# A change to a kernel

A Trainium2 kernel in raw Bass. Each change is traced through the code before it is run; then its result is given, and at the end why.

## The inputs

From the reference program:

~~~python
kernel_name = 'mk_xattn_seq_d1_seqx_r4_a8b0ba'
_drawn_inputs = setup_inputs
def setup_inputs(seed: int=0):
    np.random.seed(seed)
    _w = jnp.asarray
    def _rec_inputs():
        import jax
        import jax.numpy as jnp
        _rk = jax.random.key(seed)
        x = -0.0003929 + 0.9999 * jax.random.normal(jax.random.fold_in(_rk, 1), (1, 2048, 256), jnp.float32)
        _lenS = 2048 - jax.random.randint(jax.random.fold_in(_rk, 7), (1,), 0, max(1, 2048 // 4) + 1, jnp.int32)
        _lenS2 = 1601 - jax.random.randint(jax.random.fold_in(_rk, 8), (1,), 0, max(1, 1601 // 4) + 1, jnp.int32)
        _ctx_1024P = jax.random.normal(jax.random.fold_in(_rk, 11), (1, 16, 256), jnp.float32)
        _ctx_1024c = jax.random.dirichlet(jax.random.fold_in(_rk, 511), 0.3 * jnp.ones((16,), jnp.float32), (1, 1601))
        _ctx_1024t = jnp.einsum('bsk,bkd->bsd', _ctx_1024c, _ctx_1024P)
        _ctx_1024t = _ctx_1024t * jax.lax.rsqrt(jnp.mean(jnp.square(_ctx_1024t)) + 1e-12) * 0.953939
        ctx_1024 = 0.000227908 + 0.99994 * (_ctx_1024t + 0.3 * jax.random.normal(jax.random.fold_in(_rk, 611), (1, 1601, 256), jnp.float32))
        itok_BxS_0_255 = jax.random.randint(jax.random.fold_in(_rk, 12), (1, 2048), 0, 64, jnp.int32)
        return (x, ctx_1024, itok_BxS_0_255)
    x, ctx_1024, itok_BxS_0_255 = _rec_inputs()
    def _L0_xattn_setup():
        import jax, jax.numpy as jnp
        import numpy as np
        import math
        EPS_RMS = 1.1920929e-07
        EPS_DEN = 1e-06
        def rmsnorm(x, gamma):
            ms = jnp.mean(x * x, axis=-1, keepdims=True)
            return x * jax.lax.rsqrt(ms + EPS_RMS) * gamma
        key = jax.random.key(seed)
        ks = jax.random.split(key, 8)
        B, T, K, D = (4, 1024, 64, 256)
        x_tokens = jax.random.normal(ks[0], (B, T, D), dtype=jnp.float32)
        ctx = jax.random.normal(ks[1], (B, K, D), dtype=jnp.float32)
        idx = jnp.sort(jax.random.randint(ks[2], (B, T), 0, K), axis=-1)
        s = 1.0 / math.sqrt(D)
        Wq = jax.random.normal(ks[3], (D, D), dtype=jnp.float32) * s
        Wk = jax.random.normal(ks[4], (D, D), dtype=jnp.float32) * s
        Wv = jax.random.normal(ks[5], (D, D), dtype=jnp.float32) * s
        Wo = jax.random.normal(ks[6], (D, D), dtype=jnp.float32) * s
        return {'x_tokens': x_tokens, 'ctx': ctx, 'ctx_index_per_token': idx, 'gamma_q': jnp.ones((D,), jnp.float32), 'gamma_kv': jnp.ones((D,), jnp.float32), 'Wq': Wq, 'Wk': Wk, 'Wv': Wv, 'Wo': Wo}
    _L0_xattn_all = _L0_xattn_setup()
    _L0_xattn_in = {k: v for k, v in _L0_xattn_all.items() if k in ('gamma_q', 'gamma_kv', 'Wq', 'Wk', 'Wv', 'Wo')}
    del _L0_xattn_all
    return {'x': x, 'ctx_1024': ctx_1024, 'itok_BxS_0_255': itok_BxS_0_255, 'L0_xattn_gamma_q': _L0_xattn_in['gamma_q'], 'L0_xattn_gamma_kv': _L0_xattn_in['gamma_kv'], 'L0_xattn_Wq': _L0_xattn_in['Wq'], 'L0_xattn_Wk': _L0_xattn_in['Wk'], 'L0_xattn_Wv': _L0_xattn_in['Wv'], 'L0_xattn_Wo': _L0_xattn_in['Wo']}
def setup_inputs(seed=0):
    import zlib
    import numpy as np
    out = dict(_drawn_inputs(seed))
    spreads = {'L0_xattn_gamma_q': (1.0, 0.2), 'L0_xattn_gamma_kv': (1.0, 0.2)}
    factors = {}
    for name, (base, spread) in spreads.items():
        noise = np.random.default_rng([zlib.crc32(name.encode()), seed]).standard_normal(out[name].shape)
        drawn = base * np.exp(spread * noise) if base else spread * noise
        out[name] = jnp.asarray(drawn.astype(out[name].dtype))
    for name, factor in factors.items():
        out[name] = (out[name] * factor).astype(out[name].dtype)
    return out
~~~

## The kernel

This version passes the check below. Parts that the changes do not touch are left out, as marked.

~~~python
from contextlib import ExitStack
import numpy as np
import concourse.bass as bass
from concourse import mybir
F32 = mybir.dt.float32
F32R = mybir.dt.float32r
BF16 = mybir.dt.bfloat16
I32 = mybir.dt.int32
ALU = mybir.AluOpType
ACT = mybir.ActivationFunctionType
AX_X = mybir.AxisListType.X
P = 128
# ... lines 13 to 21 left out
def local_attention(nc, x, x_t, ctx, ctx_t, index_row, index_cols, wq_t, wkv_t, wo_t, y):
    T, D = x.shape
    HD = D // HEADS
    C = D // P
    PAIR = 2 * P
    PAIRS = T // PAIR
    LAST = PAIRS - 1
    ND = NEIGHBOURS * D
    G = 2 * ND
# ... lines 31 to 33 left out
    ROW = HALF + 2
# ... lines 35 to 40 left out
    FIRST = 2 * PAIR
    EARLY = 4 * PAIR
    with ExitStack() as stack:
        def sb(name, shape, dt=F32):
            return stack.enter_context(nc.sbuf_tensor(name, shape, dt))
        def sem(name):
            return stack.enter_context(nc.semaphore(name))
# ... lines 48 to 53 left out
        index_all = sb("index_all", [P, T], I32)
# ... lines 55 to 57 left out
        key_off_centre = sb("key_off_centre", [P, 1])
        reach_part = sb("reach_part", [REACH, 1])
        reach_max = sb("reach_max", [1, 1])
        beyond = sb("beyond", [1, 1], I32)
# ... lines 62 to 64 left out
        cx_g = sb("cx_g", [P, C, ROW])
        table = sb("table", [P, 2, ND], F32R)
# ... lines 67 to 70 left out
        rescale = sb("rescale", [ROW, 1])
        xs = sb("xs", [P, T // P, D])
# ... lines 73 to 76 left out
        onehot = sb("onehot", [P, T], F32R)
# ... lines 78 to 87 left out
        o_t = sb("o_t", [P, 2, C, PAIR])
        y_sb = sb("y_sb", [P, 2, 2, D])
        shift = sb("shift", [ROW, 2, NEIGHBOURS, P], F32R)
        scaled_v = wv[0:ROW, 1, 0:D]
        rows = sb("rows", [ROW, 2, D], F32R)
        far_cx_t = sb("far_cx_t", [P, C, ROW])
        far_cx_g = prod[:, 0:C * ROW].rearrange("p (c v) -> p c v", c=C)
        far_table = sb("far_table", [P, 2, ND], F32R)
        far_rescale = sb("far_rescale", [ROW, 1])
        far_key = sb("far_key", [P, 1])
# ... lines 98 to 103 stand in the diff
        ps_k = stack.enter_context(nc.psum_tensor("ps_k", [P, G], F32))
        ps_v = stack.enter_context(nc.psum_tensor("ps_v", [P, G], F32))
        ps_qy = stack.enter_context(nc.psum_tensor("ps_qy", [P, 2, D], F32))
        ps_t = stack.enter_context(nc.psum_tensor("ps_t", [P, C, PAIR], F32))
        key_sums = ps_t[0:ROW, 1, 0:1]
        second_q = ps_t[:, 1]
        centre = (ps_k[0:ROW, 0:D], ps_t[0:ROW, 0])
# ... lines 111 to 116 stand in the diff
        in_q = sem("in_q")
        in_o = sem("in_o")
# ... lines 119 to 126 left out
        key_ready = sem("key_ready")
# ... lines 128 to 130 left out
        max_ready = sem("max_ready")
        beyond_ready = sem("beyond_ready")
        wq_ready = sem("wq_ready")
        cx_g_ready = sem("cx_g_ready")
# ... lines 135 to 140 left out
        rescale_ready = sem("rescale_ready")
        k_table = dict(projected=sem("k_projected"), rounded=sem("k_rounded"), split=sem("k_split"),
                       shifted=sem("k_shifted"), ready=sem("k_table_ready"))
        scaled_v_ready = sem("scaled_v_ready")
        v_table = dict(projected=sem("v_projected"), rounded=sem("v_rounded"), split=sem("v_split"),
                       shifted=sem("v_shifted"), ready=sem("v_table_ready"))
        far_v_table = dict(projected=sem("far_v_projected"), rounded=sem("far_v_rounded"), split=sem("far_v_split"),
                           shifted=sem("far_v_shifted"), ready=sem("far_v_table_ready"))
# ... lines 149 to 154 stand in the diff
        first_k_picked = sem("first_k_picked")
        first_multiplied = sem("first_multiplied")
        q_ready = sem("q_ready")
# ... lines 158 to 161 left out
        multiplied = sem("multiplied")
# ... lines 163 to 178 left out
        late_v_weighed = sem("late_v_weighed")
        late_half_summed = sem("late_half_summed")
        late_summed = sem("late_summed")
        late_turned = sem("late_turned")
        late_turned_copied = sem("late_turned_copied")
        late_y_ready = sem("late_y_ready")
        late_finished = sem("late_finished")
# ... lines 186 to 203 left out
        WARM_UPS = 11
        def wait_for(eng, semaphore, value):
# ... lines 206 to 224 stand in the diff
        @block.sync
        def _(sp):
            def load_x_t(part):
                at = slice(X_T_CUTS[part] * PAIR, X_T_CUTS[part + 1] * PAIR)
                to = X_T_CUTS[part] % X_T_HELD * PAIR
                sp.dma_start(xt[:, :, to:to + at.stop - at.start], x_t_tiles[:, :, at]).then_inc(in_x_t[part], 16)
            def load_x(part):
                n = T // P // X_PARTS
                sp.dma_start(xs[:, part * n:(part + 1) * n], x_tiles[:, part * n:(part + 1) * n]).then_inc(in_x[part], 16)
            def store(p):
                sp.wait_ge(finished, p + 1)
                sp.dma_start(y_tiles[:, 2 * p:2 * p + 2], xs[:, 2 * p:2 * p + 2]).then_inc(stored, 16)
            sp.dma_start(gammas_cx_t[:, 1], ctx_t_tiles[:, 1, 0:2 + ROW]).then_inc(in_cx_t[1], 16)
            sp.dma_start(wkv[:, :, 0:D], wkv_t_tiles[:, :, 0:D]).then_inc(in_k, 16)
# ... lines 239 to 247 stand in the diff
            sp.dma_start(wo[:], wo_t.rearrange("(c p) n -> p c n", p=P)).then_inc(in_o, 16)
            load_x(2)
            load_x(3)
            sp.wait_ge(beyond_ready, 1)
            is_beyond = sp.value_load(beyond[0:1, 0:1], min_val=0, max_val=1)
            with sp.If(is_beyond > 0):
                sp.dma_start(index_all[:, 0:FIRST], index_row[:, 0:FIRST].broadcast_to([P, FIRST])).then_inc(in_index_first, 16)
                with sp.Fori(1, BLOCKS) as b:
                    sp.wait_ge(cx_g_ready, b * C)
                    sp.wait_ge(cx_squared, b)
# ... lines 258 to 269 stand in the diff
            act.dma_start(gammas_cx_t[:, 0], ctx_t_tiles[:, 0, 0:2 + ROW]).then_inc(in_cx_t[0], 16)
            act.dma_start(index_part[:], index_cols.rearrange("(a b) c -> a (b c)", a=REACH)).then_inc(in_index_part, 16)
            def scale_context(to, columns):
                for c in range(1, C, 2):
                    nc.scalar.activation(to[:, c], columns[:, c], ACT.Copy, scale=gkv[:, c]).then_inc(cx_g_ready, 1)
# ... lines 275 to 280 left out
            def round_rows(kv, scale, steps, n):
                act.wait_ge(steps["projected"], n + 1)
                nc.scalar.activation(rows[:, 0], centre[kv], ACT.Copy, scale=scale[:]).then_inc(steps["rounded"], 1)
            def fill_table(to, kv, steps, n, blocks):
                for j in blocks:
                    act.wait_ge(steps["shifted"], n * NEIGHBOURS + j + 1)
                    nc.scalar.activation(to[:, kv, j * D:(j + 1) * D], shifted[j], ACT.Copy).then_inc(steps["ready"], 1)
            act.wait_ge(ones_ready, 1)
            nc.scalar.activation(ones_root[:], ones[:, 0:1], ACT.Sqrt)
            for c in range(C):
                act.wait_ge(in_cx_t[c], 16)
            square_context(cx_t, 0)
            scale_context(cx_g, cx_t)
            row_roots(0)
# ... lines 295 to 305 stand in the diff
                    square_context(far_cx_t[:], b)
                    scale_context(far_cx_g, far_cx_t)
                    row_roots(b)
                    act.wait_ge(rescale_ready, b + 1)
                    round_rows(0, far_rescale, k_table, b)
                    fill_table(far_table, 0, k_table, b, (0, 2))
                    round_rows(1, far_rescale, far_v_table, b - 1)
                    fill_table(far_table, 1, far_v_table, b - 1, (0, 2))
            def squares(p):
                act.wait_ge(in_x[p * X_PARTS // PAIRS], 16)
                for n in (2 * p, 2 * p + 1):
                    wait_for(act, bound_ready, n)
                    nc.scalar.activation(x_sq[:], xs[:, n], ACT.Square, scale=SQUARE_SCALE,
                                         accum_out=bound[:, n:n + 1]).then_inc(bound_ready, 1)
            def copy_q(p):
                act.wait_ge(q_ready, p + 1)
                wait_for(act, multiplied, p - Q_HELD + 1)
                nc.scalar.activation(q[:, p % Q_HELD], ps_qy[:], ACT.Copy).then_inc(q_copied, 1)
            def copy_turned(p):
                act.wait_ge(turned, p + 1)
                wait_for(act, y_ready, p - 1)
                nc.scalar.activation(o_t[:, p % 2], ps_t[:], ACT.Copy).then_inc(turned_copied, 1)
            def copy_y(p):
                act.wait_ge(y_ready, p + 1)
                wait_for(act, finished, p - 1)
                nc.scalar.activation(y_sb[:, p % 2], ps_qy[:], ACT.Copy).then_inc(y_copied, 1)
            def weigh(p):
                act.wait_ge(scored, p + 1)
                wait_for(act, weighed, p)
                nc.scalar.activation(positive[:], score[:, p % 2], ACT.Relu).then_inc(clipped, 1)
# ... lines 336 to 389 stand in the diff
        def _(dve):
            def scale_context(to, columns):
                for c in range(0, C, 2):
                    nc.vector.tensor_scalar(to[:, c], columns[:, c], gkv[:, c], None, ALU.mult).then_inc(cx_g_ready, 1)
            def take_mean(n):
                dve.wait_ge(cx_summed, n + 1)
                nc.vector.tensor_scalar(mean_4th[:], key_sums, 0.25 / D, 0.25 * EPS_RMS, ALU.mult, ALU.add).then_inc(mean_ready, 1)
            def invert_norm(to, n):
                dve.wait_ge(half_root_ready, n + 1)
                nc.vector.scalar_tensor_tensor(out=double[:], in0=half_root[:], scalar=half_root[:], in1=mean_4th[:],
                                               op0=ALU.mult, op1=ALU.add).then_inc(double_ready, 1)
                dve.wait_ge(double_ready, n + 1)
                nc.vector.reciprocal(double_inv[:], double[:]).then_inc(double_inv_ready, 1)
                dve.wait_ge(double_inv_ready, n + 1)
                nc.vector.tensor_tensor(to[:], double_inv[:], half_root[:], ALU.mult).then_inc(rescale_ready, 1)
            def split_rows(kv, scale, steps, n):
                dve.wait_ge(steps["rounded"], n + 1)
                nc.vector.scalar_tensor_tensor(out=rows[:, 1], in0=centre[kv], scalar=scale[:],
                                               in1=rows[:, 0].bitcast(F32), op0=ALU.mult,
                                               op1=ALU.subtract).then_inc(steps["split"], 1)
            def fill_table(to, kv, steps, n):
                dve.wait_ge(steps["shifted"], n * NEIGHBOURS + 2)
                nc.vector.tensor_copy(to[:, kv, D:2 * D], shifted[1]).then_inc(steps["ready"], 1)
            nc.vector.memset(shift[:].bitcast(F32), 0.0).then_inc(shift_zero, 1)
            dve.wait_ge(in_cx_t[0], 16)
            scale_context(cx_g, cx_t)
            dve.wait_ge(in_index_part, 16)
            nc.vector.tensor_scalar(off_centre[:], index_part[:], -(HALF - 1) / 2, None, ALU.add).then_inc(off_centre_ready, 1)
            dve.wait_ge(off_centre_ready, 1)
# ... lines 419 to 441 stand in the diff
                nc.vector.tensor_copy(far_key[:], key[:]).then_inc(far_key_ready, 1)
                dve.wait_ge(far_cleared, 2)
                dve.wait_ge(far_key_ready, 1)
                dve.wait_ge(k_table["ready"], NEIGHBOURS)
                nc.vector.memset(far_start[:], 0.0).then_inc(far_added, 1)
                with dve.Fori(1, BLOCKS) as b:
                    dve.wait_ge(far_in, b * FAR_LOADS)
                    scale_context(far_cx_g, far_cx_t)
                    nc.vector.tensor_scalar(far_key[:], far_key[:], float(HALF), None, ALU.add).then_inc(far_key_ready, 1)
                    dve.wait_ge(far_key_ready, b + 1)
                    take_mean(b)
                    invert_norm(far_rescale, b)
                    dve.wait_ge(rescale_ready, b + 1)
                    split_rows(0, far_rescale, k_table, b)
                    fill_table(far_table, 0, k_table, b)
                    split_rows(1, far_rescale, far_v_table, b - 1)
                    fill_table(far_table, 1, far_v_table, b - 1)
                    with dve.Fori(0, PAIRS) as p:
# ... lines 460 to 463 left out
                        nc.vector.scalar_tensor_tensor(out=far_index, in0=pair_index, scalar=KEYS + 1.0,
                                                       in1=far_alias, op0=ALU.min, op1=ALU.add).then_inc(far_index_ready, 1)
                        dve.wait_ge(far_index_ready, (b - 1) * PAIRS + p + 1)
                        nc.vector.tensor_scalar(far_onehot[:], far_index, far_key[:, 0:1], None,
                                                ALU.is_equal).then_inc(far_onehot_ready, 1)
# ... lines 469 to 490 left out
            def multiply_keys(p):
                join_far_keys(p)
                dve.wait_ge(k_picked, p + 1)
                dve.wait_ge(q_copied, p + 1)
                wait_for(dve, scored, p)
                nc.vector.tensor_tensor(prod[:].rearrange(by_pair, a=2, j=NEIGHBOURS),
                                        ps_k[:].rearrange(by_pair, a=2, j=NEIGHBOURS),
                                        q[:, p % Q_HELD].unsqueeze(2).to_broadcast([P, 2, NEIGHBOURS, D]),
                                        ALU.mult).then_inc(multiplied, 1)
# ... lines 500 to 509 left out
            def sum_weights(p):
                dve.wait_ge(weighed, p + 1)
                wait_for(dve, bounded, 2 * p)
                nc.vector.tensor_reduce(total[:].rearrange("p (a h) -> p a h", a=2),
                                        weight[:, p % 2].rearrange("p (a j h) -> p a h j", a=2, j=NEIGHBOURS), AX_X,
                                        ALU.add).then_inc(totalled, 1)
            def invert_total(p):
                dve.wait_ge(bounded, 2 * p + 2)
                wait_for(dve, normalised, p)
                nc.vector.reciprocal(inverse[:], total_b[:]).then_inc(inverted, 1)
# ... lines 520 to 530 left out
            def weigh_pair(p):
                weigh_values(p).then_inc(v_weighed, 1)
            def weigh_late(p, a):
                weigh_values(p, a, a + 1).then_inc(late_v_weighed, 1)
            join_first(0, first_k_picked)
            dve.wait_ge(first_k_picked, 1)
            dve.wait_ge(first_q_copied, 1)
            multiply_first(0).then_inc(first_multiplied, 1)
# ... lines 539 to 541 left out
            multiply_first(1).then_inc(multiplied, 1)
            dve.wait_ge(first_multiplied, 1)
            sum_heads(0)
            multiply_keys(1)
            sum_weights(0)
# ... lines 547 to 579 stand in the diff
            weigh_late(6, 0)
            invert_total(7)
# ... lines 582 to 591 stand in the diff
            nc.gpsimd.memset(ident[:], 0.0).then_inc(ident_zero, 1)
            pool.wait_ge(ident_zero, 1)
# ... lines 594 to 604 left out
            pool.wait_ge(key_ready, 1)
            nc.gpsimd.iota(key[HALF:P], [[0, 1]], base=0, channel_multiplier=1,
# ... lines 607 to 615 stand in the diff
                pool.wait_ge(inverted, p + 1)
                wait_for(pool, v_weighed, p - 1)
                nc.gpsimd.tensor_tensor(weight_n[:, p % 2].rearrange("p (a j h) -> p a j h", a=2, j=NEIGHBOURS),
                                        weight[:, p % 2].rearrange("p (a j h) -> p a j h", a=2, j=NEIGHBOURS),
                                        inverse[:].rearrange("p (a h) -> p a h", a=2).unsqueeze(2).to_broadcast([P, 2, NEIGHBOURS, HEADS]),
                                        ALU.mult).then_inc(normalised, 1)
            def add_eps(p):
                pool.wait_ge(bound_ready, 2 * p + 2)
                at = slice(2 * p, 2 * p + 2)
                nc.gpsimd.tensor_scalar(bound_eps[:, at], bound[:, at], 1.0, BOUND * EPS_RMS, ALU.mult,
                                        ALU.add).then_inc(eps_added, 1)
# ... lines 627 to 634 left out
            def sum_two(p):
                pool.wait_ge(v_weighed, p + 1)
                w = wv[:, p % 2].rearrange(by_pair, a=2, j=NEIGHBOURS)
                nc.gpsimd.tensor_tensor(w[:, :, 0], w[:, :, 0], w[:, :, 1], ALU.add).then_inc(half_summed, 1)
            def sum_third(p):
                w = wv[:, p % 2].rearrange(by_pair, a=2, j=NEIGHBOURS)
                pool.wait_ge(half_summed, p + 1)
                nc.gpsimd.tensor_tensor(w[:, :, 0], w[:, :, 0], w[:, :, 2], ALU.add).then_inc(summed, 1)
            def add_x(p):
                pool.wait_ge(y_copied, p + 1)
                nc.gpsimd.tensor_tensor(xs[:, 2 * p:2 * p + 2], xs[:, 2 * p:2 * p + 2], y_sb[:, p % 2],
                                        ALU.add).then_inc(finished, 1)
            def bound_pair(p):
                add_eps(p)
                bound_total(p)
            def sum_two_late(a):
                pool.wait_ge(late_v_weighed, a + 1)
                w = wv[:, (LAST - 1) % 2].rearrange(by_pair, a=2, j=NEIGHBOURS)
                nc.gpsimd.tensor_tensor(w[:, a, 0], w[:, a, 0], w[:, a, 1], ALU.add).then_inc(late_half_summed, 1)
            def sum_third_late(a):
                pool.wait_ge(late_half_summed, a + 1)
                w = wv[:, (LAST - 1) % 2].rearrange(by_pair, a=2, j=NEIGHBOURS)
                nc.gpsimd.tensor_tensor(w[:, a, 0], w[:, a, 0], w[:, a, 2], ALU.add).then_inc(late_summed, 1)
            bound_pair(0)
            normalise(0)
            pool.wait_ge(v_table["rounded"], 1)
            pool.wait_ge(scaled_v_ready, 1)
            nc.gpsimd.tensor_tensor(rows[:, 1], scaled_v, rows[:, 0].bitcast(F32), ALU.subtract).then_inc(v_table["split"], 1)
# ... lines 663 to 677 stand in the diff
            sum_two(3)
            sum_third(3)
            bound_pair(5)
            sum_two(4)
            normalise(5)
            sum_third(4)
# ... lines 684 to 690 stand in the diff
            normalise(7)
# ... lines 692 to 697 stand in the diff
        def _(pe):
            def project_rows(columns, kv, steps):
                for c in range(C):
                    last = nc.tensor.matmul(centre[kv], columns[:, c], wkv[:, c, kv * D:(kv + 1) * D],
                                            start=c == 0, stop=c == C - 1)
                last.then_inc(steps["projected"], 1)
            def shift_rows(kv, steps, n):
                pe.wait_ge(steps["rounded"], n + 1)
                for s in range(2):
                    if s == 1:
                        pe.wait_ge(steps["split"], n + 1)
                    for j in range(NEIGHBOURS):
                        last = nc.tensor.matmul(shifted[j], shift[:, s, j], rows[:, s], start=s == 0, stop=s == 1)
                        if s == 1:
                            last.then_inc(steps["shifted"], 1)
            def sum_context(n):
                pe.wait_ge(cx_squared, n + 1)
                for c in range(C):
                    last = nc.tensor.matmul(key_sums, cx_sq[:, c], ones[:, 0:1], start=c == 0, stop=c == C - 1)
                last.then_inc(cx_summed, 1)
            def pick_tile(ps, onehots, rows_of, kv, a):
                at = a * ND
                while at < (a + 1) * ND:
                    end = min((a + 1) * ND, (at // BANK + 1) * BANK)
                    last = nc.tensor.matmul(ps[:, at:end], onehots[:, a * P:(a + 1) * P],
# ... lines 723 to 725 left out
            def pick_second(onehots, rows_of):
                at = 0
                while at < ND:
                    end = min(ND, at + BANK)
                    last = nc.tensor.matmul(first_keys[1][:, at:end], onehots[:, P:2 * P], rows_of[:, 0, at:end],
                                            start=True, stop=True)
                    at = end
                return last
# ... lines 734 to 736 left out
            def project_q_tile(p, a, to):
                at = p % X_T_HELD * PAIR
                for c in range(C):
                    last = nc.tensor.matmul(to, xt[:, c, at + a * P:at + (a + 1) * P], wq[:, c],
                                            start=c == 0, stop=c == C - 1)
                return last
            def project_q(p, after_y=None):
                pe.wait_ge(in_x_t[X_T_OF[p]], 16)
                pe.wait_ge(q_copied, p)
                if after_y is not None:
                    pe.wait_ge(y_copied, after_y + 1)
# ... lines 748 to 755 stand in the diff
                    pe.wait_ge(multiplied, PAIRS)
                else:
                    wait_for(pe, v_weighed, p)
                pick(values_bank(p), onehot[:, p * PAIR:(p + 1) * PAIR], table, 1).then_inc(v_picked, 1)
            def turn_tile(p, a, to):
                w = wv[:, p % 2].rearrange(by_pair, a=2, j=NEIGHBOURS)
                count = NEIGHBOURS if p in TURNED_THRICE else 1
                for c in range(C):
                    for j in range(count):
                        last = nc.tensor.matmul(to[:, c], w[:, a, j, c * P:(c + 1) * P], ident[:], start=j == 0,
                                                stop=j == count - 1, is_transpose=True)
                return last
            def turn(p):
                if p in TURNED_THRICE:
                    pe.wait_ge(v_weighed, p + 1)
                else:
                    pe.wait_ge(summed, p + 1)
                wait_for(pe, turned_copied, p)
                for a in range(2):
                    last = turn_tile(p, a, ps_t[:, :, a * P:(a + 1) * P])
                last.then_inc(turned, 1)
            def project_out_tile(p, a, to):
                for c in range(C):
                    last = nc.tensor.matmul(to, o_t[:, p % 2, c, a * P:(a + 1) * P], wo[:, c],
                                            start=c == 0, stop=c == C - 1)
                return last
            def project_out(p, after_q):
                pe.wait_ge(turned_copied, p + 1)
                pe.wait_ge(q_copied, after_q + 1)
                wait_for(pe, y_copied, p)
                if p == 0:
                    pe.wait_ge(in_o, 16)
                for a in range(2):
                    last = project_out_tile(p, a, ps_qy[:, a])
                last.then_inc(y_ready, 1)
            def stay_awake(count):
                for _ in range(count):
                    nc.tensor.matmul(ps_v[:, 0:2 * P], ones_half[:, 0:P], ones_half, start=True, stop=True)
            def spread_index():
# ... lines 795 to 822 stand in the diff
                    pe.wait_ge(far_added, (b - 1) * (2 * PAIRS) + 1)
                    pe.wait_ge(k_table["ready"], b * NEIGHBOURS)
                    sum_context(b)
                    pe.wait_ge(cx_g_ready, (b + 1) * C)
                    project_rows(far_cx_g, 0, k_table)
                    shift_rows(0, k_table, b)
                    project_rows(far_cx_g, 1, far_v_table)
                    pe.wait_ge(k_table["ready"], (b + 1) * NEIGHBOURS)
                    shift_rows(1, far_v_table, b - 1)
                    with pe.Fori(0, PAIRS) as p:
                        pe.wait_ge(far_v_table["ready"], b * NEIGHBOURS)
                        pe.wait_ge(far_onehot_ready, (b - 1) * PAIRS + p + 1)
                        pe.wait_ge(far_added, ((b - 1) * PAIRS + p) * 2 + 1)
# ... lines 836 to 875 stand in the diff
            turn(4)
            pick_values(6)
            turn(5)
            project_out(4, 7)
# ... lines 880 to 901 stand in the diff
           L0_xattn_Wo):
# ... lines 903 to 908 left out
    index = np.asarray(itok_BxS_0_255)
    arrays = {
        "x": x[0],
        "x_t": x[0].T,
        "ctx": ctx,
        "ctx_t": np.concatenate([np.stack([np.asarray(L0_xattn_gamma_q), np.asarray(L0_xattn_gamma_kv)]), ctx]).T,
        "index_row": index,
        "index_cols": index.reshape(P, -1),
        "wq_t": np.asarray(L0_xattn_Wq).T,
# ... lines 918 to 928 left out
~~~

## The check

Each version is built for the chip and then run in the instruction-level simulator with its race detector on. The run must end, and the outputs must be finite and agree with the reference within bounds. A version can fail by a data race, a semaphore race, a deadlock, NaN or inf, wrong values, a read of memory that it has not written, or a refusal by the build. The simulator fills memory that was never written with NaN and refuses most reads of bytes that still belong to an earlier tile. The race detector takes semaphore waits and drains, with what follows from them, as order. Queue order serves between TensorE's matmuls and transposes, except in the row-tile case below; on another engine it does not order a compute instruction's write after an earlier compute instruction's read, whatever the distance. It also counts as data races, when nothing orders them, two engines on one PSUM bank and 32-partition quadrant, reads included; two matmuls from different row tiles of one tiling mode into one bank and quadrant; and two Pool instructions in which different Q7 cores both read or both write the same 16 partitions, the cores being counted from each operand's start partition. A wait on an engine's compute instruction covers its earlier compute instructions. Most reads of SBUF or PSUM bytes last written under another tensor's name are refused, padding included.

## Change 1, to the kernel above

~~~diff
--- before.py
+++ after.py
@@ -98,6 +98,7 @@
         far_onehot = sb("far_onehot", [P, PAIR], F32R)
         far_alias = y_sb[:, 0, 0]
         far_index = y_sb[:, 0, 1]
+        second_index = y_sb[:, 1, 0]
         far_start = sb("far_start", [P, 1])
         far_k = sb("far_k", [P, PAIRS, G])
         far_v = sb("far_v", [P, PAIRS, G])
@@ -111,6 +112,7 @@
         in_index_part = sem("in_index_part")
         in_cx_t = [sem(f"in_cx_t_{c}") for c in range(C)]
         in_index_first = sem("in_index_first")
+        in_index = sem("in_index")
         in_index_rest = sem("in_index_rest")
         in_k = sem("in_k")
         in_v = sem("in_v")
@@ -149,6 +151,8 @@
         key_centred = sem("key_centred")
         index_spread = sem("index_spread")
         onehot_ready = sem("onehot_ready")
+        second_index_copied = sem("second_index_copied")
+        onehot_second_ready = sem("onehot_second_ready")
         onehot_rest_ready = sem("onehot_rest_ready")
         first_q_ready = sem("first_q_ready")
         first_q_copied = sem("first_q_copied")
@@ -206,19 +210,17 @@
             if not isinstance(value, int) or value > 0:
                 eng.wait_ge(semaphore, value)
         BANK = 512
-        late_t = {(LAST, 0): ps_t[:, :, 0:P], (LAST - 1, 0): ps_v[:, 0:D].rearrange("p (c t) -> p c t", c=C),
-                  (LAST, 1): ps_v[:, BANK:BANK + D].rearrange("p (c t) -> p c t", c=C), (LAST - 1, 1): ps_t[:, :, P:2 * P]}
-        late_y = {(LAST, 0): ps_v[:, 2 * BANK:2 * BANK + D], (LAST, 1): ps_k[:, 0:D],
-                  (LAST - 1, 1): ps_k[:, BANK:BANK + D], (LAST - 1, 0): ps_k[:, 2 * BANK:2 * BANK + D]}
-        LATE_TURNS = ((LAST, 0), (LAST - 1, 0), (LAST, 1), (LAST - 1, 1))
-        LATE_OUTPUTS = ((LAST, 0), (LAST, 1), (LAST - 1, 1), (LAST - 1, 0))
+        LATE = ((LAST - 1, 0), (LAST, 0), (LAST - 1, 1), (LAST, 1))
+        late_t = [ps_v[:, 0:D].rearrange("p (c t) -> p c t", c=C), ps_t[:, :, 0:P],
+                  ps_v[:, BANK:BANK + D].rearrange("p (c t) -> p c t", c=C), ps_t[:, :, P:2 * P]]
+        late_y = [ps_v[:, 2 * BANK:2 * BANK + D], ps_k[:, 0:D], ps_k[:, BANK:BANK + D], ps_k[:, 2 * BANK:2 * BANK + D]]
         ones_half = ones[:].bitcast(BF16)
         by_pair = "p (a j d) -> p a j d"
         X_T_CUTS = (0, 1, 2, 4, 6, 8)
         X_T_OF = [part for part in range(X_T_PARTS) for _ in range(X_T_CUTS[part], X_T_CUTS[part + 1])]
         shifted = [ps_v[:, j * BANK:j * BANK + D] for j in range(NEIGHBOURS)]
         turned_reach = ps_v[0:1, 2 * BANK:2 * BANK + REACH]
-        spread = ps_k[:, 2 * BANK:2 * BANK + FIRST]
+        spread = (ps_k[:, 2 * BANK:2 * BANK + PAIR], ps_k[:, BANK:BANK + PAIR])
         first_keys = (ps_k[:, 0:ND], ps_v[:, 0:ND])
         def values_bank(p):
             return ps_k if p == LAST else ps_v
@@ -239,9 +241,10 @@
             sp.dma_start(wq[:], wq_t.rearrange("(p c) n -> p c n", p=P)).then_inc(in_q, 16)
             load_x_t(0)
             load_x_t(1)
-            sp.dma_start(index_all[:, FIRST:T], index_row[:, FIRST:T].broadcast_to([P, T - FIRST])).then_inc(in_index_rest, 16)
+            sp.dma_start(index_all[:, FIRST:EARLY], index_row[:, FIRST:EARLY].broadcast_to([P, EARLY - FIRST])).then_inc(in_index, 16)
+            load_x_t(2)
             load_x(0)
-            load_x_t(2)
+            sp.dma_start(index_all[:, EARLY:T], index_row[:, EARLY:T].broadcast_to([P, T - EARLY])).then_inc(in_index_rest, 16)
             sp.dma_start(wkv[:, :, D:2 * D], wkv_t_tiles[:, :, D:2 * D]).then_inc(in_v, 16)
             load_x_t(3)
             load_x(1)
@@ -258,12 +261,15 @@
                     sp.dma_start(far_cx_t[:], ctx_t_tiles[:, :, bass.ds(b * HALF + 2, ROW)]).then_inc(far_in, 16)
             sp.wait_ge(q_ready, 2)
             load_x_t(4)
-            for p in range(LAST - 1):
-                store(p)
-            for i in (2, 3):
-                p, a = LATE_OUTPUTS[i]
+            def store_late(i):
+                p, a = LATE[i]
                 sp.wait_ge(late_finished, i + 1)
                 sp.dma_start(y_tiles[:, 2 * p + a], xs[:, 2 * p + a]).then_inc(stored, 16)
+            for p in range(LAST - 2):
+                store(p)
+            store_late(2)
+            store(LAST - 2)
+            store_late(3)
             sp.wait_ge(stored, 16 * (PAIRS + 2))
         @block.scalar
         def _(act):
@@ -295,11 +301,15 @@
             act.wait_ge(in_q, 16)
             for c in range(C):
                 nc.scalar.activation(wq[:, c], wq[:, c], ACT.Copy, scale=gq[:, c]).then_inc(wq_ready, 1)
+            act.wait_ge(rescale_ready, 1)
+            round_rows(0, rescale, k_table, 0)
+            act.wait_ge(index_spread, 1)
+            nc.scalar.activation(second_index, spread[1], ACT.Copy).then_inc(second_index_copied, 1)
+            fill_table(table, 0, k_table, 0, (0, 2))
+            act.wait_ge(first_q_ready, 1)
+            nc.scalar.activation(q[:, 0, 0], ps_qy[:, 0], ACT.Copy).then_inc(first_q_copied, 1)
             act.wait_ge(beyond_ready, 1)
             is_beyond = act.value_load(beyond[0:1, 0:1], min_val=0, max_val=1)
-            act.wait_ge(rescale_ready, 1)
-            round_rows(0, rescale, k_table, 0)
-            fill_table(table, 0, k_table, 0, (0, 2))
             with act.If(is_beyond > 0):
                 with act.Fori(1, BLOCKS) as b:
                     act.wait_ge(far_in, b * FAR_LOADS)
@@ -336,54 +346,57 @@
                 act.wait_ge(clipped, p + 1)
                 wait_for(act, normalised, p - 1)
                 nc.scalar.activation(weight[:, p % 2], positive[:], ACT.Square).then_inc(weighed, 1)
-            act.wait_ge(first_q_ready, 1)
-            nc.scalar.activation(q[:, 0, 0], ps_qy[:, 0], ACT.Copy).then_inc(first_q_copied, 1)
             act.wait_ge(q_ready, 1)
             nc.scalar.activation(q[:, 0, 1], second_q, ACT.Copy).then_inc(q_copied, 1)
             copy_q(1)
             weigh(0)
             squares(0)
-            squares(1)
             copy_q(2)
             round_rows(1, rescale, v_table, 0)
             nc.scalar.activation(scaled_v, centre[1], ACT.Copy, scale=rescale[:]).then_inc(scaled_v_ready, 1)
+            squares(1)
             weigh(1)
             copy_q(3)
             squares(2)
             fill_table(table, 1, v_table, 0, range(NEIGHBOURS))
             weigh(2)
+            squares(3)
             copy_q(4)
             copy_q(5)
             weigh(3)
-            squares(3)
+            squares(4)
+            copy_turned(0)
             copy_q(6)
-            copy_turned(0)
             weigh(4)
-            squares(4)
+            squares(5)
             copy_q(7)
-            squares(5)
             copy_turned(1)
             copy_y(0)
-            copy_y(1)
             weigh(5)
             copy_turned(2)
             squares(6)
+            copy_y(1)
+            squares(7)
             copy_y(2)
             copy_turned(3)
+            copy_turned(4)
             weigh(6)
-            squares(7)
-            copy_turned(4)
             copy_y(3)
             weigh(7)
+            copy_turned(5)
             copy_y(4)
-            copy_turned(5)
-            copy_y(5)
-            for i, (p, a) in enumerate(LATE_TURNS):
+            def copy_turned_late(i):
+                p, a = LATE[i]
                 act.wait_ge(late_turned, i + 1)
                 act.wait_ge(y_ready, p - 1)
-                nc.scalar.activation(o_t[:, p % 2, :, a * P:(a + 1) * P], late_t[p, a], ACT.Copy).then_inc(late_turned_copied, 1)
+                nc.scalar.activation(o_t[:, p % 2, :, a * P:(a + 1) * P], late_t[i], ACT.Copy).then_inc(late_turned_copied, 1)
+            copy_turned_late(0)
+            copy_turned_late(1)
+            copy_y(5)
+            copy_turned_late(2)
+            copy_turned_late(3)
             for i in (0, 1):
-                p, a = LATE_OUTPUTS[i]
+                p, a = LATE[i]
                 act.wait_ge(late_finished, i + 1)
                 act.dma_start(y_tiles[:, 2 * p + a], xs[:, 2 * p + a]).then_inc(stored, 16)
         @block.vector
@@ -419,23 +432,24 @@
             nc.vector.tensor_reduce(reach_part[:], off_centre[:].bitcast(F32), AX_X, ALU.max,
                                     apply_absolute_value=True).then_inc(reach_part_ready, 1)
             take_mean(0)
+            invert_norm(rescale, 0)
             dve.wait_ge(reach_part_turned, 1)
             nc.vector.tensor_reduce(reach_max[:], turned_reach, AX_X, ALU.max).then_inc(max_ready, 1)
             dve.wait_ge(max_ready, 1)
             nc.vector.tensor_scalar(beyond[:], reach_max[:], float(HALF // 2), None, ALU.is_gt).then_inc(beyond_ready, 1)
-            invert_norm(rescale, 0)
+            dve.wait_ge(rescale_ready, 1)
+            split_rows(0, rescale, k_table, 0)
             dve.wait_ge(key_centred, 1)
             dve.wait_ge(index_spread, 1)
-            nc.vector.tensor_scalar(onehot[:, 0:FIRST], spread, key_off_centre[:, 0:1], None,
+            nc.vector.tensor_scalar(onehot[:, 0:PAIR], spread[0], key_off_centre[:, 0:1], None,
                                     ALU.is_equal).then_inc(onehot_ready, 1)
+            fill_table(table, 0, k_table, 0)
             dve.wait_ge(beyond_ready, 1)
             is_beyond = dve.value_load(beyond[0:1, 0:1], min_val=0, max_val=1)
-            dve.wait_ge(rescale_ready, 1)
-            split_rows(0, rescale, k_table, 0)
-            fill_table(table, 0, k_table, 0)
             dve.wait_ge(key_ready, 2)
             with dve.If(is_beyond > 0):
                 dve.wait_ge(in_index_rest, 16)
+                dve.wait_ge(in_index, 16)
                 dve.wait_ge(in_index_first, 16)
                 nc.vector.memset(far_k[:], 0.0).then_inc(far_cleared, 1)
                 nc.vector.memset(far_v[:], 0.0).then_inc(far_cleared, 1)
@@ -547,33 +561,33 @@
             sum_heads(1)
             invert_total(0)
             multiply_keys(2)
+            sum_weights(1)
             sum_heads(2)
-            sum_weights(1)
+            invert_total(1)
             multiply_keys(3)
-            invert_total(1)
             sum_weights(2)
             sum_heads(3)
+            weigh_pair(0)
             invert_total(2)
-            weigh_pair(0)
             multiply_keys(4)
+            sum_weights(3)
             weigh_pair(1)
             sum_heads(4)
-            sum_weights(3)
+            invert_total(3)
             weigh_pair(2)
-            invert_total(3)
+            sum_weights(4)
             multiply_keys(5)
-            sum_weights(4)
+            invert_total(4)
             sum_heads(5)
             weigh_pair(3)
-            invert_total(4)
             multiply_keys(6)
             sum_weights(5)
             weigh_pair(4)
             invert_total(5)
             sum_heads(6)
             weigh_pair(5)
+            multiply_keys(7)
             sum_weights(6)
-            multiply_keys(7)
             sum_heads(7)
             invert_total(6)
             sum_weights(7)
@@ -582,10 +596,10 @@
             weigh_late(6, 1)
             weigh_late(7, 0)
             weigh_late(7, 1)
-            for i, (p, a) in enumerate(LATE_OUTPUTS):
+            for i, (p, a) in enumerate(LATE):
                 n = 2 * p + a
                 dve.wait_ge(late_y_ready, i + 1)
-                nc.vector.tensor_tensor(xs[:, n], xs[:, n], late_y[p, a], ALU.add).then_inc(late_finished, 1)
+                nc.vector.tensor_tensor(xs[:, n], xs[:, n], late_y[i], ALU.add).then_inc(late_finished, 1)
         @block.gpsimd
         def _(pool):
             nc.gpsimd.memset(ones[:], 1.0).then_inc(ones_ready, 1)
@@ -607,9 +621,13 @@
                            allow_small_or_imprecise_dtypes=True).then_inc(key_ready, 1)
             pool.wait_ge(key_ready, 2)
             nc.gpsimd.tensor_scalar(key_off_centre[:], key[:], -(HALF - 1) / 2, 1.0, ALU.add, ALU.mult).then_inc(key_centred, 1)
-            pool.wait_ge(in_index_rest, 16)
+            pool.wait_ge(second_index_copied, 1)
+            nc.gpsimd.tensor_scalar(onehot[:, PAIR:FIRST], second_index, key_off_centre[:, 0:1], None,
+                                    ALU.is_equal).then_inc(onehot_second_ready, 1)
+            pool.wait_ge(in_index, 16)
             nc.gpsimd.tensor_scalar(onehot[:, FIRST:EARLY], index_all[:, FIRST:EARLY], key[:, 0:1], None,
                                     ALU.is_equal).then_inc(onehot_rest_ready, 1)
+            pool.wait_ge(in_index_rest, 16)
             nc.gpsimd.tensor_scalar(onehot[:, EARLY:T], index_all[:, EARLY:T], key[:, 0:1], None,
                                     ALU.is_equal).then_inc(onehot_rest_ready, 1)
             def normalise(p):
@@ -663,15 +681,15 @@
             bound_pair(1)
             normalise(1)
             bound_pair(2)
+            normalise(2)
             sum_two(0)
-            normalise(2)
             sum_third(0)
+            bound_pair(3)
             sum_two(1)
             sum_third(1)
-            bound_pair(3)
-            sum_two(2)
             normalise(3)
             bound_pair(4)
+            sum_two(2)
             sum_third(2)
             add_x(0)
             normalise(4)
@@ -684,7 +702,6 @@
             add_x(1)
             add_x(2)
             bound_pair(6)
-            add_x(3)
             normalise(6)
             bound_pair(7)
             sum_two_late(0)
@@ -692,6 +709,7 @@
             sum_third_late(0)
             sum_two_late(1)
             sum_third_late(1)
+            add_x(3)
             add_x(4)
             add_x(5)
         @block.tensor
@@ -748,8 +766,12 @@
                 project_q_tile(p, 0, ps_qy[:, 0])
                 project_q_tile(p, 1, ps_qy[:, 1]).then_inc(q_ready, 1)
             def pick_keys(p):
-                wait_for(pe, onehot_rest_ready, 0 if p * PAIR < FIRST else 1 if p * PAIR < EARLY else 2)
-                pe.wait_ge(multiplied, p)
+                if p == 1:
+                    pe.wait_ge(onehot_second_ready, 1)
+                    pe.wait_ge(first_multiplied, 1)
+                else:
+                    pe.wait_ge(onehot_rest_ready, 1 if p * PAIR < EARLY else 2)
+                    pe.wait_ge(multiplied, p)
                 pick(ps_k, onehot[:, p * PAIR:(p + 1) * PAIR], table, 0).then_inc(k_picked, 1)
             def pick_values(p):
                 if p == LAST:
@@ -795,28 +817,28 @@
                 pe.wait_ge(shift_ready, 2)
                 pe.wait_ge(off_centre_ready, 1)
                 for n in range(FIRST // P):
-                    last = nc.tensor.matmul(spread[:, n * P:(n + 1) * P],
+                    last = nc.tensor.matmul(spread[n // 2][:, n % 2 * P:(n % 2 + 1) * P],
                                             shift[0:REACH, 0, 0, n:n + 1].to_broadcast([REACH, P]), off_centre[:],
                                             start=True, stop=True)
                 last.then_inc(index_spread, 1)
             pe.wait_ge(ones_ready, 1)
             stay_awake(WARM_UPS)
             sum_context(0)
-            spread_index()
+            stay_awake(3)
+            pe.wait_ge(in_k, 16)
+            pe.wait_ge(cx_g_ready, C)
+            project_rows(cx_g, 0, k_table)
             pe.wait_ge(reach_part_ready, 1)
             pe.wait_ge(ident_ready, 1)
             nc.tensor.transpose(turned_reach, reach_part[:], ident[0:REACH, 0:REACH]).then_inc(reach_part_turned, 1)
-            stay_awake(2)
-            pe.wait_ge(in_k, 16)
-            pe.wait_ge(cx_g_ready, C)
-            project_rows(cx_g, 0, k_table)
-            pe.wait_ge(beyond_ready, 1)
-            is_beyond = pe.value_load(beyond[0:1, 0:1], min_val=0, max_val=1)
+            spread_index()
+            pe.wait_ge(max_ready, 1)
+            shift_rows(0, k_table, 0)
             pe.wait_ge(in_x_t[X_T_OF[0]], 16)
             pe.wait_ge(wq_ready, C)
             project_q_tile(0, 0, ps_qy[:, 0]).then_inc(first_q_ready, 1)
-            pe.wait_ge(max_ready, 1)
-            shift_rows(0, k_table, 0)
+            pe.wait_ge(beyond_ready, 1)
+            is_beyond = pe.value_load(beyond[0:1, 0:1], min_val=0, max_val=1)
             with pe.If(is_beyond > 0):
                 pe.wait_ge(in_v, 16)
                 with pe.Fori(1, BLOCKS) as b:
@@ -836,40 +858,42 @@
                         pick(ps_k, far_onehot, far_table, 0)
                         pick(ps_v, far_onehot, far_table, 1).then_inc(far_picked, 1)
                 pe.wait_ge(far_added, 1 + 2 * PAIRS * (BLOCKS - 1))
-            project_q_tile(0, 1, second_q).then_inc(q_ready, 1)
             pe.wait_ge(k_table["ready"], NEIGHBOURS)
             pe.wait_ge(onehot_ready, 1)
+            pe.wait_ge(second_index_copied, 1)
             pick_tile(ps_k, onehot, table, 0, 0).then_inc(first_k_picked, 1)
+            project_q_tile(0, 1, second_q).then_inc(q_ready, 1)
             pick_second(onehot, table).then_inc(k_picked, 1)
             project_q(1)
             pick_keys(1)
             project_q(2)
-            pick_keys(2)
             pe.wait_ge(in_v, 16)
             project_rows(cx_g, 1, v_table)
+            pick_keys(2)
             project_q(3)
+            pe.wait_ge(multiplied, 1)
+            shift_rows(1, v_table, 0)
             pick_keys(3)
-            shift_rows(1, v_table, 0)
             project_q(4)
-            pick_keys(4)
             pe.wait_ge(v_table["ready"], NEIGHBOURS)
             pick_values(0)
+            pick_keys(4)
             project_q(5)
             pick_values(1)
             project_q(6)
+            pick_keys(5)
             turn(0)
             pick_values(2)
-            pick_keys(5)
             project_q(7)
+            turn(1)
             pick_values(3)
-            turn(1)
             project_out(0, 7)
             pick_keys(6)
+            turn(2)
             project_out(1, 7)
-            turn(2)
             pick_values(4)
+            project_out(2, 7)
             pick_keys(7)
-            project_out(2, 7)
             turn(3)
             pick_values(5)
             project_out(3, 7)
@@ -880,22 +904,23 @@
             pick_values(7)
             project_out(5, 7)
             def turn_late(i):
-                p, a = LATE_TURNS[i]
+                p, a = LATE[i]
                 if p in TURNED_THRICE:
                     pe.wait_ge(late_v_weighed, 2 * (p - LAST + 1) + a + 1)
                 else:
                     pe.wait_ge(late_summed, a + 1)
-                turn_tile(p, a, late_t[p, a]).then_inc(late_turned, 1)
+                turn_tile(p, a, late_t[i]).then_inc(late_turned, 1)
             def project_out_late(i):
-                p, a = LATE_OUTPUTS[i]
-                pe.wait_ge(late_turned_copied, LATE_TURNS.index((p, a)) + 1)
-                project_out_tile(p, a, late_y[p, a]).then_inc(late_y_ready, 1)
+                p, a = LATE[i]
+                pe.wait_ge(late_turned_copied, i + 1)
+                project_out_tile(p, a, late_y[i]).then_inc(late_y_ready, 1)
             turn_late(0)
             turn_late(1)
+            project_out_late(0)
             turn_late(2)
-            project_out_late(0)
+            pe.wait_ge(late_v_weighed, 4)
+            project_out_late(1)
             turn_late(3)
-            project_out_late(1)
             project_out_late(2)
             project_out_late(3)
 def kernel(x, ctx_1024, itok_BxS_0_255, L0_xattn_gamma_q, L0_xattn_gamma_kv, L0_xattn_Wq, L0_xattn_Wk, L0_xattn_Wv,
~~~

### Trace

1. The diff, in order.
 - Names: `second_index = y_sb[:, 1, 0]`; semaphores `in_index`, `second_index_copied`, `onehot_second_ready`.
 - `LATE` replaces two orders. `late_t` and `late_y` become lists. `spread` becomes two pieces, in banks 2 and 1 of `ps_k`.
 - SP: the index load is split at `EARLY`, and the late stores are interleaved.
 - ACT: `second_index` is copied, the first q copy moves above the branch, and squares and copies are reordered.
 - DVE: `invert_norm` and `split_rows` come earlier, `onehot[:, 0:PAIR]` only is built, and the pair steps are reordered.
 - Pool: a new compare makes `onehot[:, PAIR:FIRST]`, there is a wait on `in_index`, and sums and `add_x(3)` move.
 - PE: the prologue, `pick_keys`, the pair order and the late turns change.

2. Sizes: T=2048, PAIR=256, PAIRS=8, LAST=7. D=256, C=2, NEIGHBOURS is 3 (three `shifted` banks), ND=768, G=1536. `ps_k` has three banks, `ps_v` three, `ps_qy` one and `ps_t` one. `second_index` is [128, 256] F32, and so is `spread[1]`. It aliases `y_sb`, so its bytes need no new space.

3. Stores: do the counts reach 16·10? SP issues `store(0..4)`, `store_late(2)`, `store(5)` and `store_late(3)`, which is 8; ACT issues 2. The total of 10 equals `PAIRS + 2`. Closed.

4. Does the late tail collide in PSUM? `turn_late(0)` writes `ps_v` bank 0 after `late_summed` 1, hence after weigh (6,0), its only reader. `turn_late(1)` writes `ps_t`; `project_out(5)` had waited `turned_copied` 6. For p=7 it waits `late_v_weighed` 3, so weigh (6,1) has left bank 2 before `project_out_late(0)` writes there. `project_out_late(1)` writes `ps_k` bank 0, which `pick_values(7)` had filled; `pe.wait_ge(late_v_weighed, 4)` closes that. `turn_late(3)` shares the `ps_t` bank with `late_t[1]`, and `project_out_late(1)` has already waited `late_turned_copied` 2. No collision.

5. Can the tail hang? `copy_y(5)` waits `finished` 4, so `add_x(3)`, now after `sum_third_late(1)`. That needs `late_v_weighed` 2 only, which does not depend on `copy_y(5)`. `project_out(5)` needs `copy_y(4)`, which needs `add_x(2)`, still early. The chain ends.

6. Middle order: can `weigh_pair(5)` before `multiply_keys(7)` hang? It needs `pick_values(5)`, which PE issues after `pick_keys(7)` (`multiplied` 7, from `multiply_keys(6)`) and `turn(3)`. `turn(3)` needs pair 3 only. `copy_turned(0)` before `copy_q(6)` needs `pick_keys(5)`, so `multiplied` 5, whose `q_copied` 5 comes from an earlier ACT copy. `project_out(2)` before `pick_keys(7)` needs `copy_y(1)` and `copy_turned(2)`, both ahead of `weigh(6)` on ACT. No cycle in the printed waits.

7. Prologue banks: does `spread_index` strike a reader of `ps_k`? `centre[0]` is bank 0; the spreads write banks 2 and 1. ACT reads bank 1 and DVE bank 2. `shift_rows(0)` reuses the `ps_v` bank of `turned_reach` after `max_ready` 1. `pick_tile` into `ps_k` banks 0 and 1 comes after `k_table["ready"]` 3, `onehot_ready` and `second_index_copied`; both spread readers and both bank 0 readers are done. `project_q_tile(0, 1, second_q)` is in the bank of `key_sums`, whose reader `take_mean(0)` precedes the rescale chain. Closed.

8. `y_sb[:, 1, 0]` is written by `copy_y(1)` later. Does the Pool read of `second_index` finish first? PE waits `onehot_second_ready` in `pick_keys(1)`, and `y_ready` 2 follows. Closed.

9. The new Pool compare: who writes each input, and what orders it? `second_index` is guarded by `pool.wait_ge(second_index_copied, 1)`. The other input is `key_off_centre[:, 0:1]`. Its writer is the Pool instruction directly before, `nc.gpsimd.tensor_scalar(key_off_centre[:], key[:], ...).then_inc(key_centred, 1)`. Between the two stands only the wait on `second_index_copied`. In the earlier code only DVE read that tensor, behind `dve.wait_ge(key_centred, 1)`; Pool's own next instructions read `key`, covered by `pool.wait_ge(key_ready, 2)`.

10. Does `second_index_copied` imply `key_centred` indirectly? The copy on ACT waits `rescale_ready` 1, the k projection and `index_spread` 1. `index_spread` on PE follows `shift_ready` 2, `off_centre_ready`, `reach_part_ready`, `ident_ready`, `in_k`, `cx_g_ready` and `cx_squared`. DVE's part up to `rescale_ready` is `take_mean(0)` and `invert_norm(rescale, 0)`, both before its wait on `key_centred`; `split_rows` also stands before that wait. Pool's setup increments that lead into this chain are issued before the `key_off_centre` write. The producers of `shift_ready` lie in left-out lines, but the printed Pool lines from the write onward carry no such increment. No printed edge runs from completion of the write to `second_index_copied`.

11. Can Pool queue order stand in? The Trainium skill's page "GPSIMD Engine Reference" says completion gates what waits on the instruction's semaphore and does not hold back the next Pool instruction. Its measured stale read concerns partitions of another core; here both operands start at partition 0, so cores match, and stale silicon bytes are not shown for this case. The check's detector, however, takes semaphore waits and drains as order, and among compute instructions grants queue order only to TensorE's matmuls and transposes, except in the row-tile case. The write and the adjacent read of `key_off_centre` therefore have nothing ordering them. The code elsewhere waits on its own engine before such a read, as with `pool.wait_ge(half_summed, p + 1)`.

12. Remaining places: `onehot[:, FIRST:EARLY]` waits `in_index` and the rest waits `in_index_rest`; `pick_keys` 2..3 wait 1 and 4..7 wait 2, matching the two increments. `pick_keys(1)` waits `first_multiplied` rather than `multiplied` 1, yet `k_picked` 1 filled `first_keys[1]` in `ps_v`, read by the second multiply, while `ps_k` belongs to the first. The v rows wait `multiplied` 1 before `ps_v`. Sound.

13. Weighing: banks, counts and cross-engine waits close. The fault lies in setup on the path always taken: Pool reads `key_off_centre` right after writing it, without waiting for `key_centred`. Values may come out right, but a data race report is expected first.

Verdict before the run: it fails with a data race (chance of passing: 9 in 100).

### Result

The version failed with a data race.

~~~text
RaceCondition: Single-core race (core 0)
READ(key_off_centre) without proper synchronization with prior op WRITE(key_off_centre) which is Pool instruction #13, but this READ is only synchronized with Pool instructions through #12.
Prior Instruction I-785 :  PL TensorScalarPtr wait:S[key_ready]>=2 out=[dt.float32@key_off_centre_set:[[1, 128], [1, 1]]] in=[dt.float32@key_set:[[1, 128], [1, 1]], -31.5, 1] op0=AluOpType.add reverse0=False op1=AluOpType.mult reverse1=False apply_transpose=False is_tensor_scalar_addr=False is_scalar_tensor_tensor=False is_tensor_tensor_scan=False negate_second_output=False  update:S[key_centred]++1
Current Instruction I-787 :  PL TensorScalarPtr wait:S[second_index_copied]>=1 out=[dt.float32r@onehot_set+256:[[2048, 128], [1, 256]]] in=[dt.float32@y_sb_set+512:[[1024, 128], [1, 256]], dt.float32@key_off_centre_set:[[1, 128], [1, 1]]] op0=AluOpType.is_equal reverse0=False op1=AluOpType.bypass reverse1=False apply_transpose=False is_tensor_scalar_addr=False is_scalar_tensor_tensor=False is_tensor_tensor_scan=False negate_second_output=False  update:S[onehot_second_ready]++1
~~~

## Trying a fix

Step 9 found this: the READ is I-787, the new onehot compare, synchronized only through Pool #12; the unsynchronized WRITE of key_off_centre is I-785, Pool #13, which increments key_centred. The repair supplies Pool's own wait on key_centred before the compare; no semaphore increment is missing.

~~~diff
--- before.py
+++ after.py
@@ -622,4 +622,5 @@
             pool.wait_ge(key_ready, 2)
             nc.gpsimd.tensor_scalar(key_off_centre[:], key[:], -(HALF - 1) / 2, 1.0, ALU.add, ALU.mult).then_inc(key_centred, 1)
+            pool.wait_ge(key_centred, 1)
             pool.wait_ge(second_index_copied, 1)
             nc.gpsimd.tensor_scalar(onehot[:, PAIR:FIRST], second_index, key_off_centre[:, 0:1], None,
~~~

The wait orders the compare after the completed write of key_off_centre. Its increment belongs to an earlier Pool instruction that needs only key_ready 2, so it adds no cycle, and the DVE wait on the same semaphore keeps its count. No storage changes. The remaining risk is a second fault hidden by this early stop, in the reordered pair steps or the late PSUM banks; the printed waits there close, so passing is likely. Chance of passing: 87 in 100.

The patched version passed the check.

The run confirms that the missing Pool wait was the fault, and the check showed no second one; the patched version was not run on a chip. The patch cures the fault: the compare now follows the completed write. It gives up only a possible overlap of these two Pool instructions and keeps the whole change. No other printed place shows the same slip.

## Why change 1 failed

The deciding rule comes from the check: order comes from semaphore waits and drains, and Pool queue order did not serve for this read after a write. Before the change the only printed reader of `key_off_centre` was DVE, behind its own `dve.wait_ge(key_centred, 1)`.

Both operands start at partition 0, so each Q7 core would read the partitions it wrote itself. The measured stale read that step 11 takes from the Trainium skill concerns another core's partitions. Harm on a chip is unclear here; not run.

The trace in hindsight. The forecasts were right: the trace expected the data race, and the try expected the patched version to pass. The deciding steps 9, 10 and 11 hold. Step 6 is slightly false where it says that `turn(3)` needs pair 3 only: its `wait_for(pe, turned_copied, p)` also waits for `turned_copied` 3, from `copy_turned(2)`, which stands ahead of `weigh(6)` on ACT, so its conclusion holds. Step 10 rested partly on left-out lines for the producers of `shift_ready`; the message settles that doubt. Recounted: 8 stores on SP plus 2 on ACT make 10; `copy_y(5)` needs `finished` 4, from `add_x(3)`; `pick_keys(7)` needs `multiplied` 7, from `multiply_keys(6)`. The tail, bank and deadlock doubts of steps 3 to 8 and 12 are settled for the checked run in the simulator by the patched version's pass.

To carry over. When a compare moves to Pool, the engine that also writes one of its operands, check every operand for a wait or an explicit drain that covers its own producer; a wait for the other operand, unless its chain follows that write's completion, or for an earlier Pool instruction, does not cover the write just before.
